# A change to a kernel

A Trainium2 kernel in raw Bass. Each change is traced through the code before it is run; then its result is given, and at the end why.

## The kernel

This version passes the check below. Parts that the changes do not touch are left out, as marked.

~~~python
from contextlib import ExitStack
import concourse.bass as bass
from concourse import mybir
from concourse.alu_op_type import AluOpType as ALU
F32 = mybir.dt.float32
F32R = mybir.dt.float32r
F16 = mybir.dt.float16
BF16 = mybir.dt.bfloat16
F8E5 = mybir.dt.float8e5
I32 = mybir.dt.int32
ACT = mybir.ActivationFunctionType
AX = mybir.AxisListType
P = 128
# ... lines 14 to 16 left out
WT_COLS = 3 * 512
CHUNK_TILES = 12
# ... lines 19 to 28 left out
        for lag, body in stages:
# ... lines 30 to 41 left out
def wait_item(eng, sem, n, back=0, per=1, of=None):
# ... lines 43 to 47 left out
def wait_slot(eng, sem, n, slot, slots, dmas=1):
# ... lines 49 to 51 left out
class Memory:
# ... lines 53 to 58 left out
    def sem(self, name):
        return self.ctx.enter_context(self.nc.semaphore(name))
    def sems(self, name, n):
        return [self.sem(f"{name}{i}") for i in range(n)]
def split_matmul(pe, out, stationary, moving, first, last):
    for n, (a, b) in enumerate(HIHI_HILO_LOHI):
        mm = pe.matmul(out, stationary[a], moving[b], start=first and n == 0, stop=last and n == 2)
    return mm
def ticks(n_ticks, stages):
    for t in range(n_ticks):
        for lag, count, body in stages:
            if 0 <= t - lag < count:
                body(t - lag)
def weight_place(W, i):
    c, kind, j = i // CHUNK_TILES, i % CHUNK_TILES // 4, i % 4
    at = kind * 512 + j * P
    return [w[:, c % 2, :, at:at + P] for w in W]
def attend(nc, io, shared, W):
    B, S, D = io["x"].shape
    ST, DB = S // P, D // P
    NX, NL, RING = 5, 4, 6
    NW = 2 * CHUNK_TILES
    NS = 512 // BLOCK
    with ExitStack() as ctx:
        m = Memory(nc, ctx)
        X = m.sbuf("x_tiles", [P, NX, ST, D])
        C = m.sbuf("ctx_tiles", [P, 2, ST, D])
        CT = m.sbuf("ctx_transposed", [P, DB, S])
        Q = m.sbuf("q", [P, ST, D])
        Qp = [m.sbuf(f"q_{s}", [P, ST, D], F32R) for s in ("hi", "lo")]
        Kp = [m.sbuf(f"k_{s}", [P, 2, ST, D], F32R) for s in ("hi", "lo")]
        Vp = [m.sbuf(f"vT_{s}", [P, 2, DB, S], F32R) for s in ("hi", "lo")]
        Ep = [m.sbuf(f"exp_{s}", [P, RING, D], F32R) for s in ("hi", "lo")]
        L = m.sbuf("w_tiles", [P, NL, 512])
# ... lines 93 to 109 left out
        cw_rows, summ = Q[0:2 * B, 0], Q[0:B, 1]
# ... lines 111 to 117 left out
        x_loaded, x_stored = m.sems("x_loaded", 3), m.sems("x_stored", 2)
        c_loaded, ct_loaded = m.sems("c_loaded", 2), m.sem("ct_loaded")
        w_loaded = m.sems("w_loaded", NL)
# ... lines 121 to 126 left out
        q_ready, qhi_ready, qlo_ready = m.sem("q_ready"), m.sem("qhi_ready"), m.sem("qlo_ready")
        khi_ready, klo_ready = m.sem("khi_ready"), m.sem("klo_ready")
        vhi_ready, vlo_ready = m.sem("vhi_ready"), m.sem("vlo_ready")
# ... lines 130 to 134 left out
        w_turned, w_hi, w_lo = m.sem("w_turned"), m.sem("w_hi"), m.sem("w_lo")
# ... lines 136 to 142 left out
        x_out = shared["x1"].rearrange("(b t p) d -> b p t d", p=P, t=ST)
        w_in = io["w_tiles"].rearrange("(i p) d -> i p d", p=P)
        gates, ident = shared["gates"], shared["ident"]
# ... lines 146 to 157 left out
        def _(sp):
            def load_x(n):
                if n >= NX:
                    sp.wait_ge(x_stored[(n - NX) % 2], loaded_at(n - NX, 2))
# ... lines 162 to 172 stand in the diff
                    sp.wait_ge(w_turned, i - NL + 1)
                sp.dma_start(L[:, i % NL], w_in[i]).then_inc(w_loaded[i % NL], 16)
            def const(dst, src, loaded=consts_loaded):
                sp.dma_start(dst, src).then_inc(loaded, 16)
# ... lines 177 to 183 left out
            load_w(0)
            load_w(1)
            load_ct(0)
            load_c(1)
            const(gates[:, 0:2], io["g_xattn"].rearrange("(a n) -> a n", a=1).to_broadcast([P, 2]))
            const(gates[:, 2:4], io["g_ffn"].rearrange("(a n) -> a n", a=1).to_broadcast([P, 2]))
            load_w(2)
            load_x(2)
            load_w(3)
            next_w = NL
            for t in range(T_ALL):
                while next_w < min(NW, w_first(t + 2)):
                    load_w(next_w)
                    next_w += 1
                if 3 <= t + 2 < B:
                    load_x(t + 2)
                if 1 <= t - 1 < B:
                    load_ct(t - 1)
# ... lines 202 to 208 stand in the diff
                if t == B // 2:
                    const(WinT[:], io["W_inT"].rearrange("(e p) n -> p e n", p=P), projections_loaded)
                    const(bin_[:], io["b_in"], projections_loaded)
# ... lines 212 to 214 left out
            sp.dma_start(shared["summary"], summ).then_inc(summary_stored, 16)
# ... lines 216 to 219 left out
        def _(pool):
            pool.memset(ident[:], 0.0).then_inc(const_order, 1)
            pool.memset(shared["minus_half"][:], -0.5).then_inc(const_order, 1)
# ... lines 223 to 227 left out
            def rstd_of(n):
# ... lines 229 to 234 left out
                own_wait(pool, shared["passed_pool"])
                pool.tensor_scalar(veps[:], mv[:, h, :, 1], LN_EPS, float(D), ALU.add, ALU.mult).then_inc(rstd_order, 1)
                pool.tensor_scalar(minus_mean[:], mv[:, h, :, 0], -1.0, None, ALU.mult).then_inc(rstd_order, 1)
                pool.wait_ge(rstd_order, n * 3 + 2)
                pool.tensor_tensor(rstd[:, h], veps[:], shared["minus_half"][:, 0:ST], ALU.pow).then_inc(rstd_order, 1)
                pool.wait_ge(rstd_order, n * 3 + 3)
                pool.tensor_tensor(shift[:, h], minus_mean[:], rstd[:, h], ALU.mult).then_inc(shift_ready, 1)
# ... lines 242 to 255 stand in the diff
                pool.tensor_tensor(w, w, A[:, i % 2], ALU.subtract).then_inc(w_sub, 1)
                pool.wait_ge(w_sub, i + 1)
                wb = w.rearrange("p (k i) -> p k i", i=BLOCK)
                pool.tensor_tensor(wb, wb, w_scale[:, i % NL].unsqueeze(2).to_broadcast([P, NS, BLOCK]),
                                   ALU.mult).then_inc(w_back, 1)
            rstd_of(0)
            for t in range(T_ALL):
# ... lines 263 to 268 left out
                if at_tick(t - 1, 1) is not None:
# ... lines 270 to 272 left out
                if at_tick(t, 0) is not None:
                    w_values(at_tick(t, 0))
        @block.scalar
        def _(act):
            act.wait_ge(consts_loaded, 16 * CONSTS)
            act.activation(gates[:], gates[:], ACT.Tanh).then_inc(gates_ready, 1)
            act.activation(keep[0:1, 1:2], keep[0:1, 0:1], ACT.Sigmoid).then_inc(keep_ready, 1)
            def k_hi(n):
# ... lines 281 to 283 left out
                    act.wait_ge(cw_added, n - 1)
                act.activation(Kp[0][:, h], C[:, h], ACT.Copy).then_inc(khi_ready, 1)
            def norm(n, t):
# ... lines 287 to 293 stand in the diff
                act.wait_ge(q_ready, (n + 1) * ST)
                if n:
                    act.wait_ge(scores_ready, n * DB)
                act.activation(Qp[0][:], Q[:], ACT.Copy).then_inc(qhi_ready, 1)
# ... lines 298 to 302 left out
            def e_hi(n, e):
                h, at = n % 2, n * DB + e
                act.wait_ge(rz_ready, n * 2 + e // 2 + 1)
                if at >= RING:
                    before, k = divmod(at - RING, DB)
# ... lines 308 to 311 left out
                act.activation(Ep[0][:, at % RING], pS[e][:], ACT.Copy, scale=rz[:, h, e:e + 1]).then_inc(ehi_ready, 1)
            def v_hi(n):
# ... lines 314 to 317 left out
                act.activation(Vp[0][:, h], CT[:], ACT.Copy).then_inc(vhi_ready, 1)
            def w_absolute(i):
# ... lines 320 to 322 left out
                act.activation(A[:, i % 2], L[:, i % NL], ACT.Abs, scale=ROUNDER_GAIN).then_inc(w_abs, 1)
            def w_high(i):
                act.wait_ge(w_turned, i + 1)
                act.activation(weight_place(W, i)[0], pT[:].rearrange("p (k i) -> p k i", i=P), ACT.Copy).then_inc(w_hi, 1)
            for t in range(T_ALL):
# ... lines 328 to 345 left out
                if at_tick(t, 0) is not None:
# ... lines 347 to 356 left out
        def _(dve):
# ... lines 358 to 363 left out
            def norm_aggregate(n):
                if n >= 2:
                    dve.wait_ge(shift_ready, n - 1)
                for k in range(ST):
                    dve.wait_ge(stats_ready, n * ST + k + 1)
                    own_wait(dve, shared["passed_dve"])
# ... lines 370 to 373 left out
            def inverse_sums(n, pair):
                h = n % 2
                dve.wait_ge(exps_ready, n * DB + pair * 2 + 2)
                own_wait(dve, shared["passed_dve"])
                dve.reciprocal(rz[:, h, pair * 2:pair * 2 + 2], zsum[:, h, pair * 2:pair * 2 + 2]).then_inc(rz_ready, 1)
            def e_lo(n, e):
                h, at = n % 2, n * DB + e
                dve.wait_ge(ehi_ready, at + 1)
                dve.scalar_tensor_tensor(out=Ep[1][:, at % RING], in0=pS[e][:], scalar=rz[:, h, e:e + 1],
                                         in1=Ep[0][:, at % RING].bitcast(F32), op0=ALU.mult,
                                         op1=ALU.subtract).then_inc(elo_ready, 1)
# ... lines 385 to 389 left out
            def w_values(i):
# ... lines 391 to 395 left out
                dve.tensor_scalar(scale, scale, 1.0 / FP8_MAX, SCALE_MIN, ALU.mult, ALU.max).then_inc(w_order, 1)
# ... lines 397 to 399 left out
                dve.tensor_tensor(w, w, rinv.unsqueeze(2).to_broadcast([P, NS, BLOCK]), ALU.mult).then_inc(w_order, 1)
            def w_round(i):
# ... lines 402 to 404 left out
                dve.tensor_tensor(L[:, i % NL], L[:, i % NL], A[:, i % 2], ALU.add).then_inc(w_front, 1)
            def w_low(i):
                hi, lo = weight_place(W, i)
                dve.wait_ge(w_hi, i + 1)
                dve.tensor_tensor(lo, pT[:].rearrange("p (k i) -> p k i", i=P), hi.bitcast(F32), ALU.subtract).then_inc(w_lo, 1)
# ... lines 410 to 414 left out
            dve.tensor_tensor_scan(row[:, ::-1], keep[0:1, 1:2].to_broadcast([1, S]), ones[0:1, 0:1].to_broadcast([1, S]),
                                   0.0, ALU.mult, ALU.add).then_inc(row_ready, 1)
            dve.wait_ge(weights_psum, 1)
            dve.tensor_scalar(wcol[:], pT[:, 0:ST], 1.0 / S, None, ALU.mult).then_inc(weights_ready, 1)
# ... lines 419 to 423 left out
            for k in range(ST):
                dve.tensor_tensor(wsel[:, k, 2 * B + 1:2 * B + 2], wcol[:, k:k + 1],
                                  wsel[:, k, 2 * B:2 * B + 1].bitcast(F32), ALU.subtract).then_inc(wsel_ready, 1)
# ... lines 427 to 429 left out
            for t in range(T_ALL):
# ... lines 431 to 437 left out
                if at_tick(t - 2, 1) is not None:
# ... lines 439 to 447 left out
                if at_tick(t, 0) is not None:
# ... lines 449 to 452 left out
                if at_tick(t, 0) is not None:
                    w_round(at_tick(t, 0))
                if at_tick(t - 1, 0) is not None:
                    w_low(at_tick(t - 1, 0))
                if at_tick(t, 1) is not None:
# ... lines 458 to 460 left out
                if at_tick(t, 1) is not None:
                    w_round(at_tick(t, 1))
                if t == B:
# ... lines 464 to 467 left out
                    dve.tensor_scalar(bw[:], bin_[:], sumw[:, 0:1], None, ALU.mult).then_inc(states_ready, 1)
# ... lines 469 to 472 left out
                    dve.tensor_tensor(cw[:], cw[:], halves[:, :, :, 1], ALU.add).then_inc(cw_ready, 1)
                    dve.wait_ge(states_psum, 1)
                    dve.wait_ge(states_ready, 1)
                    for e in range(DB):
                        dve.tensor_scalar(states[:, e], pC[:, e * B:(e + 1) * B], bw[:, e:e + 1], None, ALU.add).then_inc(states_ready, 1)
# ... lines 478 to 480 left out
        def _(pe):
            pe.wait_ge(row_ready, 1)
            for k in range(ST):
                mm = pe.matmul(pT[:, k:k + 1], row[0:1, k * P:(k + 1) * P], ones[0:1, 0:1], start=True, stop=True)
            mm.then_inc(weights_psum, 1)
            pe.wait_ge(weights_ready, 1)
            for k in range(ST):
                mm = pe.matmul(pT[:, 8:9], ones[:], wcol[:, k:k + 1], start=k == 0, stop=k == ST - 1)
# ... lines 489 to 496 stand in the diff
                    for k in range(ST):
                        mm = split_matmul(pe, pS[e][:], [x[:, h, k, e * P:(e + 1) * P] for x in Kp],
                                          [x[:, k] for x in Qp], k == 0, k == ST - 1)
                    mm.then_inc(scores_ready, 1)
            def weigh_ctx(n):
                h, at = n % 2, 2 * B - 2 * n
                if n == 0:
                    pe.wait_ge(wsel_ready, 1 + 2 * ST)
                for k in range(ST):
                    for part in (0, 1):
                        mm = pe.matmul(pC[0:2 * B, :], wsel[:, k, at:at + 2 * B], Kp[part][:, h, k],
                                       start=n == 0 and k == 0 and part == 0, stop=n == B - 1 and k == ST - 1 and part == 1)
# ... lines 509 to 515 stand in the diff
                    for k in range(ST):
                        if e == 0 and n:
                            pe.wait_ge(out_added, (n - 1) * ST + k + 1)
                        mm = split_matmul(pe, pO[k][:], [v[:, h, e, k * P:(k + 1) * P] for v in Vp],
                                          [x[:, at % RING] for x in Ep], e == 0, e == DB - 1)
                        if e == DB - 1:
                            mm.then_inc(out_ready, 1)
                    if e < DB - 1:
                        mm.then_inc(e_used, 1)
            def turn_w(i):
# ... lines 526 to 529 left out
                else:
                    pe.wait_ge(w_lo, i)
                for k in range(DB):
                    mm = pe.transpose(pT[:, k * P:(k + 1) * P], L[:, i % NL, k * P:(k + 1) * P], ident[:])
                mm.then_inc(w_turned, 1)
            for t in range(T_ALL):
# ... lines 536 to 539 left out
                if at_tick(t - 1, 0) is not None:
# ... lines 541 to 543 left out
                if at_tick(t - 1, 1) is not None:
                    turn_w(at_tick(t - 1, 1))
                if t == B:
                    pe.wait_ge(rows_ready, 1)
                    pe.wait_ge(w_lo, NW)
                    for e in range(DB):
                        mm = pe.transpose(pT[:, e * 2 * B:(e + 1) * 2 * B], cw_rows[:, e * P:(e + 1) * P], ident[0:2 * B, 0:2 * B])
                    mm.then_inc(cw_turned, 1)
                    pe.wait_ge(projections_loaded, 16 * 4)
                    pe.wait_ge(cw_ready, 2)
                    for e in range(DB):
                        for h in range(DB):
                            mm = pe.matmul(pC[:, e * B:(e + 1) * B], WinT[:, h, e * P:(e + 1) * P], cw[:, h], start=h == 0, stop=h == DB - 1)
                    mm.then_inc(states_psum, 1)
                    pe.wait_ge(states_ready, 1 + DB)
                    for e in range(DB):
                        pe.matmul(pT[0:B, :], states[:, e], WoutT[:, e], start=e == 0, stop=False)
                    pe.matmul(pT[0:B, :], ones[0:1, 0:B], bout[:], start=False, stop=True).then_inc(summary_psum, 1)
def mx_ffn(nc, io, shared, Ws):
# ... lines 563 to 571 stand in the diff
    with ExitStack() as ctx:
        m = Memory(nc, ctx)
        XR = m.sbuf("x_residual", [P, D])
        XE = m.sbuf("x_quantised", [P, 2, D])
        V = m.sbuf("h_quantised", [P, 2, 512])
        A, A_x, A_w = (m.sbuf(f"{n}_rounders", [P, 512], BF16) for n in ("h", "x", "w2"))
        XT = [m.sbuf(f"xT_{s}", [P, 2, DB, P], F32R) for s in ("hi", "lo")]
        HT = [m.sbuf(f"hT_{s}", [P, KB, P], F32R) for s in ("hi", "lo")]
        L = m.sbuf("w_tiles2", [P, NL, 512])
        stats, mv = m.sbuf("ln_stats2", [P, 6]), m.sbuf("mean_var2", [P, 2])
        veps, minus_mean = m.sbuf("var_eps2", [P, 1]), m.sbuf("minus_mean2", [P, 1])
        rstd, shift = m.sbuf("rstd2", [P, 1]), m.sbuf("minus_mean_rstd2", [P, 1])
        h_scale, x_scale, w_scale = m.sbuf("h_scales", [P, 2, NS]), m.sbuf("x_scales", [P, 2, NS]), m.sbuf("w_scales2", [P, NL, NS])
        rinv = m.sbuf("scale_inverses", [P, 3, NS])
        pG = [m.psum(f"pGate{i}") for i in range(2)]
# ... lines 587 to 593 stand in the diff
        rstd_order, shift_ready = m.sem("rstd_order2"), m.sem("shift_ready2")
        normed = m.sem("normed")
        x_order, x_abs, x_max, x_front, x_sub, x_deq = (m.sem(f"x2_{n}") for n in ("order", "abs", "max", "front", "sub", "deq"))
        x_turned, x_hi, x_lo = m.sem("x_turned"), m.sem("x_hi"), m.sem("x_lo")
        gu_ready, silu_ready, h_ready = m.sem("gate_up_ready"), m.sem("silu_ready"), m.sem("h_ready")
        h_order, h_abs, h_max, h_front, h_sub, h_deq = (m.sem(f"h2_{n}") for n in ("order", "abs", "max", "front", "sub", "deq"))
        h_turned, h_hi, h_lo = m.sem("h_turned"), m.sem("h_hi"), m.sem("h_lo")
        w_order, w_abs, w_max, w_front, w_sub, w_deq = (m.sem(f"w2_{n}") for n in ("order", "abs", "max", "front", "sub", "deq"))
        w_turned, w_hi, w_lo = m.sem("w2_turned"), m.sem("w2_hi"), m.sem("w2_lo")
        down_done, y_added = m.sem("down_done"), m.sem("y_added")
        block = ctx.enter_context(nc.Block())
# ... lines 605 to 615 stand in the diff
            dve.wait_ge(order, n * 4 + 1)
            dve.tensor_scalar(scale, scale, 1.0 / FP8_MAX, SCALE_MIN, ALU.mult, ALU.max).then_inc(order, 1)
            dve.wait_ge(order, n * 4 + 2)
            dve.reciprocal(inverse, scale).then_inc(order, 1)
            dve.wait_ge(order, n * 4 + 3)
            dve.tensor_tensor(Vb, Vb, inverse.unsqueeze(2).to_broadcast([P, NS, BLOCK]), ALU.mult).then_inc(order, 1)
        def quantise_round(dve, absolute, largest, front, n, V_, A_):
# ... lines 623 to 625 left out
            dve.tensor_tensor(V_, V_, A_, ALU.add).then_inc(front, 1)
        def quantise_back(pool, front, sub, deq, n, V_, A_, scale):
            Vb = V_.rearrange("p (k i) -> p k i", i=BLOCK)
            pool.wait_ge(front, n + 1)
            pool.tensor_tensor(V_, V_, A_, ALU.subtract).then_inc(sub, 1)
            pool.wait_ge(sub, n + 1)
            pool.tensor_tensor(Vb, Vb, scale.unsqueeze(2).to_broadcast([P, NS, BLOCK]), ALU.mult).then_inc(deq, 1)
        @block.sync
        def _(sp):
            def load_early(v):
                if v >= 2:
# ... lines 637 to 650 stand in the diff
                for part in (0, 1):
# ... lines 652 to 661 stand in the diff
                if n >= NL:
                    sp.wait_ge(w_turned, n - NL + 1)
                sp.dma_start(L[:, n % NL], w_in[i]).then_inc(w_loaded[n % NL], 16)
            load_early(0)
            load_early(1)
            load_w(FIRST_W)
            load_w(FIRST_W + 1)
            load_residual(0)
            for u in range(first, last):
                if u % 2 and 0 <= (u + 1) // 2 < NT:
# ... lines 672 to 691 stand in the diff
                mm.then_inc(turned, 1)
            def pX_free():
                if user:
                    pe.wait_ge(*user.pop())
            def turn_x(v):
                pe.wait_ge(x_deq, v + 1)
                pX_free()
                turn(pX, XE[:, v % 2], x_turned)
                user.append((x_lo, v + 1))
            def turn_w(i):
                n = i - FIRST_W
                pe.wait_ge(w_deq, n + 1)
                pX_free()
# ... lines 705 to 726 stand in the diff
                if u:
# ... lines 728 to 742 stand in the diff
                    turn_h(u - 3)
                if 0 <= u - 4 < NU:
                    down(u - 4)
                if u % 2 and 0 <= (u + 1) // 2 < NT:
                    turn_x((u + 1) // 2)
                if 0 <= u < NU:
                    gate_up(u)
                if w_at(u, 2) is not None:
                    turn_w(w_at(u, 2))
        @block.scalar
        def _(act):
            def silu(u):
                act.wait_ge(gu_ready, u + 1)
# ... lines 756 to 758 left out
            def h_high(u):
                act.wait_ge(h_turned, u + 1)
                if u:
                    act.wait_ge(down_done, u)
                act.activation(HT[0][:], pH[:].rearrange("p (k i) -> p k i", i=P), ACT.Copy).then_inc(h_hi, 1)
# ... lines 764 to 768 left out
            def norm(v):
                act.wait_ge(shift_ready, v + 1)
                act.activation(XE[:, v % 2], XE[:, v % 2], ACT.Identity, bias=shift[:, 0:1], scale=rstd[:, 0:1]).then_inc(normed, 1)
            def x_absolute(v):
                act.wait_ge(x_order, (v + 1) * 4)
                if v:
                    act.wait_ge(x_sub, v)
                act.activation(A_x[:], XE[:, v % 2], ACT.Abs, scale=ROUNDER_GAIN).then_inc(x_abs, 1)
# ... lines 777 to 783 stand in the diff
                n = i - FIRST_W
                act.wait_ge(w_order, (n + 1) * 4)
                if n:
                    act.wait_ge(w_sub, n)
                act.activation(A_w[:], L[:, n % NL], ACT.Abs, scale=ROUNDER_GAIN).then_inc(w_abs, 1)
            def w_high(i):
                act.wait_ge(w_turned, i - FIRST_W + 1)
                act.activation(weight_place(Ws[1], i)[0], pX[:].rearrange("p (k i) -> p k i", i=P), ACT.Copy).then_inc(w_hi, 1)
            for u in range(first, last):
                if 0 <= u - 1 < NU:
                    silu(u - 1)
                if w_at(u, 3) is not None:
                    w_high(w_at(u, 3))
                if 0 <= u - 3 < NU:
                    h_high(u - 3)
                if u % 2 and 0 <= (u + 3) // 2 < NT:
                    norm((u + 3) // 2)
                if 0 <= u - 1 < NU:
                    h_absolute(u - 1)
                if u % 2 and 0 <= (u + 1) // 2 < NT:
                    x_high((u + 1) // 2)
                if u % 2 and 0 <= (u + 3) // 2 < NT:
                    x_absolute((u + 3) // 2)
                if w_at(u, 0) is not None:
                    w_absolute(w_at(u, 0))
        @block.vector
        def _(dve):
            def norm_stats(v):
                dve.wait_ge(xe_loaded[v % 2], 16 * (v // 2 + 1))
                if v:
                    dve.wait_ge(shift_ready, v)
                dve.bn_stats(stats[:], XE[:, v % 2]).then_inc(stats_ready, 1)
                dve.wait_ge(stats_ready, v + 1)
                own_wait(dve, shared["passed_dve"])
                dve.bn_aggr(mv[:], stats[:]).then_inc(mv_ready, 1)
            def x_values(v):
                dve.wait_ge(normed, v + 1)
                quantise_front(dve, x_order, v, XE[:, v % 2], x_scale[:, v % 2], rinv[:, 1])
            def x_round(v):
                quantise_round(dve, x_abs, x_max, x_front, v, XE[:, v % 2], A_x[:])
            def x_low(v):
                dve.wait_ge(x_hi, v + 1)
                dve.tensor_tensor(XT[1][:, v % 2], pX[:].rearrange("p (k i) -> p k i", i=P),
                                  XT[0][:, v % 2].bitcast(F32), ALU.subtract).then_inc(x_lo, 1)
            def hidden(u):
                V_ = V[:, u % 2]
                dve.wait_ge(silu_ready, u + 1)
                dve.tensor_tensor(V_, V_, pU[u % 2][:], ALU.mult).then_inc(h_ready, 1)
# ... lines 832 to 835 left out
            def h_low(u):
                dve.wait_ge(h_hi, u + 1)
                dve.tensor_tensor(HT[1][:], pH[:].rearrange("p (k i) -> p k i", i=P), HT[0][:].bitcast(F32),
                                  ALU.subtract).then_inc(h_lo, 1)
            def w_values(i):
                n = i - FIRST_W
                dve.wait_ge(w_loaded[n % NL], 16 * (n // NL + 1))
                quantise_front(dve, w_order, n, L[:, n % NL], w_scale[:, n % NL], rinv[:, 2])
            def w_round(i):
                n = i - FIRST_W
                quantise_round(dve, w_abs, w_max, w_front, n, L[:, n % NL], A_w[:])
            def w_low(i):
                hi, lo = weight_place(Ws[1], i)
# ... lines 849 to 858 stand in the diff
                if 0 <= u - 1 < NU:
                    hidden(u - 1)
                if 0 <= u - 3 < NU:
                    h_low(u - 3)
                if 0 <= u - 1 < NU:
                    h_round(u - 1)
                if u % 2 == 0:
                    if 0 <= (u + 2) // 2 < NT:
# ... lines 867 to 879 stand in the diff
                    w_round(w_at(u, 1))
        @block.gpsimd
        def _(pool):
            def rstd_of(v):
# ... lines 884 to 887 left out
                own_wait(pool, shared["passed_pool"])
                pool.tensor_scalar(veps[:], mv[:, 1:2], LN_EPS, None, ALU.add).then_inc(rstd_order, 1)
                pool.tensor_scalar(minus_mean[:], mv[:, 0:1], -1.0, None, ALU.mult).then_inc(rstd_order, 1)
                pool.wait_ge(rstd_order, v * 3 + 2)
                pool.tensor_tensor(rstd[:], veps[:], shared["minus_half"][:, 0:1], ALU.pow).then_inc(rstd_order, 1)
                pool.wait_ge(rstd_order, v * 3 + 3)
                pool.tensor_tensor(shift[:], minus_mean[:], rstd[:], ALU.mult).then_inc(shift_ready, 1)
            for u in range(first, last):
                if 0 <= u - 1 < NU:
                    quantise_back(pool, h_front, h_sub, h_deq, u - 1, V[:, (u - 1) % 2], A[:], h_scale[:, (u - 1) % 2])
                if u % 2 == 0:
                    v = (u + 2) // 2
                    if 0 <= v < NT:
                        quantise_back(pool, x_front, x_sub, x_deq, v, XE[:, v % 2], A_x[:], x_scale[:, v % 2])
                    if 0 <= (u + 4) // 2 < NT:
                        rstd_of((u + 4) // 2)
                if w_at(u, 1) is not None:
                    n = w_at(u, 1) - FIRST_W
                    quantise_back(pool, w_front, w_sub, w_deq, n, L[:, n % NL], A_w[:], w_scale[:, n % NL])
def fp4_ffn(nc, io, shared, Wp, out):
    B = shared["summary"].shape[0]
    T, D = shared["x2"].shape
    F = io["fp4_inner"]
    DB, FB = D // P, F // P
    GT = 512 // P
    NG = T // (GT * P)
    GB = B // NG
    U = 2
    RING = 3
    USES = FB * DB + GT
    assert USES % RING == 0
    BLOCK_COLS = 2 * DB * P + D
    CH = 512
# ... lines 921 to 924 left out
    with ExitStack() as ctx:
# ... lines 926 to 932 left out
        Z = m.sbuf("z_group", [P, GT, D])
        summ = m.sbuf("summary_bc", [P, GB, D])
        gamma, beta = m.sbuf("gamma_bc", [P, D]), m.sbuf("beta_bc", [P, D])
        XT = [m.sbuf(f"x3T_{s}", [P, U, DB, GT * P], F32R) for s in ("hi", "lo")]
# ... lines 937 to 939 left out
        HT = [m.sbuf(f"h3_{s}", [P, 2, GT * P], F32R) for s in ("hi", "lo")]
# ... lines 941 to 946 left out
        pY = [m.psum(f"p3Y{i}") for i in range(GT)]
        shift_loaded = m.sem("shift_loaded")
        words_loaded, scales_loaded = m.sems("words_loaded", 2), m.sems("scales_loaded", 2)
# ... lines 950 to 955 left out
        x_loaded, stored = m.sems("x3_loaded", U), m.sems("x3_stored", U)
# ... lines 957 to 960 left out
        x_turned, x_hi, x_lo = m.sem("x3_turned"), m.sem("x3_hi"), m.sem("x3_lo")
        gu_ready, silu_ready, h_ready = m.sem("gu3_ready"), m.sem("silu3_ready"), m.sem("h3_ready")
        h_hi, h_lo, down_done = m.sem("h3_hi"), m.sem("h3_lo"), m.sem("down3_done")
        squared, meps_ready, rrms_ready, grms_ready = (m.sem(n) for n in ("squared", "meps_r", "rrms_r", "grms_r"))
        y_added = m.sem("y3_added")
        block = ctx.enter_context(nc.Block())
        gates, minus_half = shared["gates"], shared["minus_half"]
        x_in = shared["x2"].rearrange("(g t p) d -> g p t d", p=P, t=GT)
        x_out = out.rearrange("b (t p) d -> (b t) p d", p=P).rearrange("(g t) p d -> g p t d", t=GT)
        def gate_w(part, g, b, up):
            at = b * 2 * CH + g * P if part else b * BLOCK_COLS + (up * DB + g) * P
# ... lines 972 to 978 left out
        def parity(slot, b):
# ... lines 980 to 1000 left out
        def _(sp):
# ... lines 1002 to 1051 left out
        def _(dve):
# ... lines 1053 to 1158 left out
            def add_y(n, slot):
                wait_item(dve, rrms_ready, n)
                dve.tensor_scalar(grms[:], rrms[:], gates[:, 3:4], None, ALU.mult).then_inc(grms_ready, 1)
                wait_item(dve, grms_ready, n)
                for t in range(GT):
                    dve.scalar_tensor_tensor(out=X[:, slot, t], in0=pY[t][:], scalar=grms[:, t:t + 1], in1=X[:, slot, t],
                                             op0=ALU.mult, op1=ALU.add).then_inc(y_added, 1)
# ... lines 1166 to 1183 left out
        def _(pool):
# ... lines 1185 to 1208 left out
            def w_lo(i):
# ... lines 1210 to 1228 left out
        def _(act):
# ... lines 1230 to 1258 left out
            def w_hi(i):
# ... lines 1260 to 1278 left out
        def _(pe):
            def gate(n, slot, b, groups):
# ... lines 1281 to 1285 left out
                for g in groups:
# ... lines 1287 to 1291 left out
                    for part in (0, 1):
                        mm = pe.matmul(ring(b * DB + g)[:], gate_w(0, g, b, 0), XT[part][:, slot, g],
                                       start=part == 0, stop=part == 1)
                    mm.then_inc(group_ready, 1)
            def up(n, slot, b):
# ... lines 1297 to 1303 left out
                for g in range(DB):
                    mm = split_matmul(pe, pU[:], [gate_w(s, g, b, 1) for s in (0, 1)],
                                      [x[:, slot, g] for x in XT], g == 0, g == DB - 1)
                mm.then_inc(gu_ready, 1)
            def down(n, slot, b, tiles):
# ... lines 1309 to 1311 left out
                for t in tiles:
                    if b == 0:
                        wait_item(pe, y_added, n, back=1, per=GT, of=t)
                    mm = split_matmul(pe, pY[t][:], [x[:, h, t * P:(t + 1) * P] for x in HT],
# ... lines 1316 to 1318 left out
            def turn(n, slot):
                wait_item(pe, normed, n, per=3)
                for t in range(GT):
# ... lines 1322 to 1327 left out
                    for g in range(DB):
                        mm = pe.transpose(bank[:, g * P:(g + 1) * P], Z[:, t, g * P:(g + 1) * P], shared["ident"][:])
# ... lines 1330 to 1348 left out
def fp4_layer(nc, io, shared, out):
    D, F = shared["x2"].shape[1], io["fp4_inner"]
# ... lines 1351 to 1355 left out
def build(nc, io, out, debug=None):
    B, S, D = io["x"].shape
    T = B * S
    with ExitStack() as ctx:
        m = Memory(nc, ctx)
        shared = {
            "gates": m.sbuf("tanh_gates", [P, 4]), "ident": m.sbuf("identity", [P, P]),
            "minus_half": m.sbuf("minus_half", [P, 4]),
            **{f"passed_{e}": m.sem(f"passed_{e}") for e in ("sp", "dve", "pool")},
            "x1": nc.dram_tensor("x_after_attention", [T, D], F32, kind="Internal").ap(),
            "xm": nc.dram_tensor("x_after_half_ffn", [T, D], F32, kind="Internal").ap(),
            "x2": nc.dram_tensor("x_after_mx_ffn", [T, D], F32, kind="Internal").ap(),
            "xT": [nc.dram_tensor(f"x_quantisedT_{s}", [T // P, P, D], F32, kind="Internal").ap() for s in ("hi", "lo")],
            "summary": nc.dram_tensor("summary", [B, D], F32, kind="Internal").ap(),
        }
        with ExitStack() as weights:
            w = Memory(nc, weights)
            W = [[w.sbuf(f"mx_w{pair}_{s}", [P, 2, 4, WT_COLS], F32R, side="right") for s in ("hi", "lo")] for pair in range(1)]
# ... lines 1374 to 1377 left out
def kernel(**inputs):
# ... lines 1379 to 1382 left out
    D = a["x"].shape[-1]
# ... lines 1384 to 1413 left out
~~~

## The check

Each version is built for the chip and then run in the instruction-level simulator with its race detector on. The run must end, and the outputs must be finite and agree with the reference within bounds. A version can fail by a data race, a semaphore race, a deadlock, NaN or inf, wrong values, a read of memory that it has not written, or a refusal by the build. The simulator fills memory that was never written with NaN and refuses most reads of bytes that still belong to an earlier tile.

## Change 1, to the kernel above

~~~diff
--- before.py
+++ after.py
@@ -162,11 +162,11 @@
                 sp.dma_start(X[:, n % NX], x_in[n]).then_inc(x_loaded[n % 3], 16)
             def load_c(n):
                 if n >= 2:
-                    sp.wait_ge(klo_ready, n - 1)
+                    sp.wait_ge(klo_ready, (n - 1) * ST)
                 sp.dma_start(C[:, n % 2], c_in[n]).then_inc(c_loaded[n % 2], 16)
             def load_ct(n):
                 if n >= 1:
-                    sp.wait_ge(vlo_ready, n)
+                    sp.wait_ge(vlo_ready, n * 2)
                 sp.dma_start(CT[:], ct_in[n]).then_inc(ct_loaded, 16)
             def load_w(i):
                 if i >= NL:
@@ -202,7 +202,7 @@
                 if 2 <= t + 2 < B:
                     load_c(t + 2)
                 if t == B:
-                    sp.wait_ge(klo_ready, B)
+                    sp.wait_ge(klo_ready, B * ST)
                     const(WoutT, io["W_outT"].rearrange("(e p) n -> p e n", p=P), projections_loaded)
                 if 0 <= t - 2 < B:
                     store_x(t - 2)
@@ -242,14 +242,17 @@
             def k_lo(n):
                 h = n % 2
                 pool.wait_ge(khi_ready, n + 1)
-                pool.tensor_tensor(Kp[1][:, h], C[:, h], Kp[0][:, h].bitcast(F32), ALU.subtract).then_inc(klo_ready, 1)
+                for k in range(ST):
+                    pool.tensor_tensor(Kp[1][:, h, k], C[:, h, k], Kp[0][:, h, k].bitcast(F32), ALU.subtract).then_inc(klo_ready, 1)
             def q_lo(n):
                 pool.wait_ge(qhi_ready, n + 1)
-                pool.tensor_tensor(Qp[1][:], Q[:], Qp[0][:].bitcast(F32), ALU.subtract).then_inc(qlo_ready, 1)
+                for k in range(ST):
+                    pool.tensor_tensor(Qp[1][:, k], Q[:, k], Qp[0][:, k].bitcast(F32), ALU.subtract).then_inc(qlo_ready, 1)
             def v_lo(n):
                 h = n % 2
                 pool.wait_ge(vhi_ready, n + 1)
-                pool.tensor_tensor(Vp[1][:, h], CT[:], Vp[0][:, h].bitcast(F32), ALU.subtract).then_inc(vlo_ready, 1)
+                for half in (slice(0, 2), slice(2, 4)):
+                    pool.tensor_tensor(Vp[1][:, h, half], CT[:, half], Vp[0][:, h, half].bitcast(F32), ALU.subtract).then_inc(vlo_ready, 1)
             def w_values(i):
                 w = L[:, i % NL]
                 pool.wait_ge(w_front, i + 1)
@@ -287,7 +290,7 @@
                 h = n % 2
                 act.wait_ge(shift_ready, n + 1)
                 if n:
-                    act.wait_ge(qlo_ready, n)
+                    act.wait_ge(qlo_ready, n * ST)
                 act.activation(Q[:, t], X[:, n % NX, t], ACT.Identity, bias=shift[:, h, t:t + 1],
                                scale=rstd[:, h, t:t + 1]).then_inc(q_ready, 1)
             def q_hi(n):
@@ -489,8 +492,8 @@
             mm.then_inc(weights_psum, 1)
             def scores(n):
                 h = n % 2
-                pe.wait_ge(klo_ready, n + 1)
-                pe.wait_ge(qlo_ready, n + 1)
+                pe.wait_ge(klo_ready, (n + 1) * ST)
+                pe.wait_ge(qlo_ready, (n + 1) * ST)
                 for e in range(DB):
                     if n:
                         pe.wait_ge(elo_ready, (n - 1) * DB + e + 1)
@@ -509,7 +512,7 @@
                 mm.then_inc(cw_added, 1)
             def out(n):
                 h = n % 2
-                pe.wait_ge(vlo_ready, n + 1)
+                pe.wait_ge(vlo_ready, (n + 1) * 2)
                 for e in range(DB):
                     at = n * DB + e
                     pe.wait_ge(elo_ready, at + 1)
@@ -563,9 +566,17 @@
     D = shared["x1"].shape[1]
     T = shared["x1"].shape[0]
     NT, DB, KB = T // P, D // P, 512 // P
-    NV = 2 * NT
-    NU = 2 * NV
-    HALF = NU // 2
+    EARLY = NT // 2
+    visits = [(t, (0, 1)) for t in range(NT)]
+    visits += [(t, (2,)) for t in range(EARLY)] + [(t, (2, 3)) for t in range(EARLY, NT)] + [(t, (3,)) for t in range(EARLY)]
+    NV = len(visits)
+    units = [(v, c) for v, (_, chunks) in enumerate(visits) for c in chunks]
+    NU = len(units)
+    first_unit = [units.index((v, chunks[0])) for v, (_, chunks) in enumerate(visits)]
+    last_unit = [units.index((v, chunks[-1])) for v, (_, chunks) in enumerate(visits)]
+    visit_ending = {u: v for v, u in enumerate(last_unit)}
+    source_visit = [max((w for w in range(v) if visits[w][0] == t), default=None) for v, (t, _) in enumerate(visits)]
+    final_visit = [all(w <= v for w in range(NV) if visits[w][0] == t) for v, (t, _) in enumerate(visits)]
     NS = 512 // BLOCK
     FIRST_W, LAST_W = 2 * CHUNK_TILES, 4 * CHUNK_TILES
     NL = 2
@@ -587,7 +598,7 @@
         pU = [m.psum(f"pUp{i}") for i in range(2)]
         pY = [m.psum(f"pY{i}") for i in range(2)]
         pH, pX = m.psum("pHT"), m.psum("pXT")
-        xe_loaded, xr_loaded, xr_stored = m.sems("xe_loaded", 2), m.sem("xr_loaded"), m.sem("xr_stored")
+        xe_loaded, xr_loaded, xr_stored = m.sems("xe_loaded", 2), m.sems("xr_loaded", 2), m.sems("xr_stored", 2)
         xt_loaded, xt_stored = m.sems("xt_loaded", 2), m.sems("xt_stored", 2)
         w_loaded = m.sems("w2_loaded", NL)
         stats_ready, mv_ready = m.sem("stats_ready2"), m.sem("mv_ready2")
@@ -605,11 +616,17 @@
         gates, ident = shared["gates"], shared["ident"]
         w_in = io["w_tiles"].rearrange("(i p) d -> i p d", p=P)
         first, last = -4, NU + 6
-        def rows(v):
-            return slice(v % NT * P, (v % NT + 1) * P)
+        def rows(t):
+            return slice(t * P, (t + 1) * P)
+        def residual(v):
+            return XR[:] if v < NT else XE[:, v % 2]
+        def times(v):
+            return 16 * (v // 2 + 1)
+        W_SPAN = first_unit[NT + EARLY] - 4
+        w_base = {i: (i - FIRST_W) * W_SPAN // (LAST_W - FIRST_W) for i in range(FIRST_W, LAST_W)}
+        w_tile_at = {u: i for i, u in w_base.items()}
         def w_at(u, lag):
-            i = FIRST_W + (u - lag) // 2
-            return i if (u - lag) % 2 == 0 and FIRST_W <= i < LAST_W else None
+            return w_tile_at.get(u - lag)
         def quantise_front(dve, order, n, V_, scale, inverse):
             Vb = V_.rearrange("p (k i) -> p k i", i=BLOCK)
             dve.tensor_reduce(scale, Vb, AX.X, ALU.max, apply_absolute_value=True).then_inc(order, 1)
@@ -637,14 +654,20 @@
                     sp.wait_ge(x_turned, v - 1)
                 sp.dma_start(XE[:, v % 2], shared["x1"][rows(v), :]).then_inc(xe_loaded[v % 2], 16)
             def load_residual(v):
-                if v:
-                    sp.wait_ge(xr_stored, 16 * v)
+                if 1 <= v < NT:
+                    sp.wait_ge(xr_stored[(v - 1) % 2], times(v - 1))
+                elif v >= NT + 2:
+                    sp.wait_ge(xr_stored[v % 2], times(v - 2))
+                elif v >= NT:
+                    sp.wait_ge(x_turned, NT)
+                if v >= NT:
+                    sp.wait_ge(xr_stored[source_visit[v] % 2], times(source_visit[v]))
                 source = shared["x1"] if v < NT else shared["xm"]
-                sp.dma_start(XR[:], source[rows(v), :]).then_inc(xr_loaded, 16)
+                sp.dma_start(residual(v), source[rows(visits[v][0]), :]).then_inc(xr_loaded[v % 2], 16)
             def store_residual(v):
                 sp.wait_ge(y_added, v + 1)
-                target = shared["xm"] if v < NT else shared["x2"]
-                sp.dma_start(target[rows(v), :], XR[:]).then_inc(xr_stored, 16)
+                target = shared["x2"] if final_visit[v] else shared["xm"]
+                sp.dma_start(target[rows(visits[v][0]), :], residual(v)).then_inc(xr_stored[v % 2], 16)
             def spill(v):
                 sp.wait_ge(x_hi, v + 1)
                 sp.wait_ge(x_lo, v + 1)
@@ -652,10 +675,10 @@
                     sp.dma_start(shared["xT"][part][v].rearrange("p (k i) -> p k i", i=P), XT[part][:, v % 2].bitcast(F32))\
                         .then_inc(xt_stored[v % 2], 16)
             def reload(v):
-                sp.wait_ge(gu_ready, 2 * (v - 2) + 2)
+                sp.wait_ge(gu_ready, last_unit[v - 2] + 1)
                 sp.wait_ge(xt_stored[v % 2], 16 * NT)
                 for part in (0, 1):
-                    sp.dma_start(XT[part][:, v % 2].bitcast(F32), shared["xT"][part][v % NT].rearrange("p (k i) -> p k i", i=P))\
+                    sp.dma_start(XT[part][:, v % 2].bitcast(F32), shared["xT"][part][visits[v][0]].rearrange("p (k i) -> p k i", i=P))\
                         .then_inc(xt_loaded[v % 2], 16)
             def load_w(i):
                 n = i - FIRST_W
@@ -672,20 +695,24 @@
                     if (u + 1) // 2 + 2 < NT:
                         load_early((u + 1) // 2 + 2)
                     spill((u + 1) // 2)
-                if u % 2 == 0:
-                    if NT <= u // 2 + 1 < NV:
-                        reload(u // 2 + 1)
-                    if 0 <= (u - 6) // 2 < NV:
-                        store_residual((u - 6) // 2)
-                        if (u - 6) // 2 + 1 < NV:
-                            load_residual((u - 6) // 2 + 1)
-                    i = w_at(u, 2)
-                    if i is not None and i + NL < LAST_W:
-                        load_w(i + NL)
-            sp.wait_ge(xr_stored, 16 * NV)
+                v = visit_ending.get(u - 1)
+                if v is not None and NT <= v + 2 < NV:
+                    reload(v + 2)
+                v = visit_ending.get(u - 5)
+                if v is not None:
+                    if v >= NT - 2 and v + 2 < NV:
+                        load_residual(v + 2)
+                    store_residual(v)
+                    if v + 1 < NT:
+                        load_residual(v + 1)
+                i = w_at(u, 2)
+                if i is not None and i + NL < LAST_W:
+                    load_w(i + NL)
+            for parity in (0, 1):
+                sp.wait_ge(xr_stored[parity], times(NV - 2 + (NV + parity) % 2))
         @block.tensor
         def _(pe):
-            user = []
+            user, seen = [], set()
             def turn(target, source, turned):
                 for k in range(DB):
                     mm = pe.transpose(target[:, k * P:(k + 1) * P], source[:, k * P:(k + 1) * P], ident[:])
@@ -705,22 +732,23 @@
                 turn(pX, L[:, n % NL], w_turned)
                 user.append((w_lo, n + 1))
             def gate_up(u):
-                v, c = u // 2, u % 2
-                W = Ws[u // HALF]
-                if c == 0 and v < NT:
+                v, c = units[u]
+                W = Ws[c // 2]
+                if u == first_unit[v] and v < NT:
                     pe.wait_ge(x_hi, v + 1)
                     pe.wait_ge(x_lo, v + 1)
-                elif c == 0:
+                elif u == first_unit[v]:
                     pe.wait_ge(xt_loaded[v % 2], 32 * ((v - NT) // 2 + 1))
-                if u in (HALF, HALF + 1):
-                    pe.wait_ge(w_hi, (c + 1) * CHUNK_TILES)
-                    pe.wait_ge(w_lo, (c + 1) * CHUNK_TILES)
+                if c >= 2 and c not in seen:
+                    seen.add(c)
+                    pe.wait_ge(w_hi, (c - 1) * CHUNK_TILES)
+                    pe.wait_ge(w_lo, (c - 1) * CHUNK_TILES)
                 if u >= 2:
                     pe.wait_ge(h_ready, u - 1)
                 for out, at in ((pG[u % 2], 0), (pU[u % 2], 512)):
                     for k in range(DB):
                         mm = split_matmul(pe, out[:], [x[:, v % 2, k] for x in XT],
-                                          [w[:, c, k, at:at + 512] for w in W], k == 0, k == DB - 1)
+                                          [w[:, c % 2, k, at:at + 512] for w in W], k == 0, k == DB - 1)
                 mm.then_inc(gu_ready, 1)
             def turn_h(u):
                 pe.wait_ge(h_deq, u + 1)
@@ -728,15 +756,15 @@
                     pe.wait_ge(h_lo, u)
                 turn(pH, V[:, u % 2], h_turned)
             def down(u):
-                v, c = u // 2, u % 2
-                W = Ws[u // HALF]
+                v, c = units[u]
+                W = Ws[c // 2]
                 pe.wait_ge(h_hi, u + 1)
                 pe.wait_ge(h_lo, u + 1)
-                if c == 0 and v >= 2:
+                if u == first_unit[v] and v >= 2:
                     pe.wait_ge(y_added, v - 1)
                 for k in range(KB):
-                    mm = split_matmul(pe, pY[v % 2][:], [h[:, k] for h in HT], [w[:, c, k, 1024:1536] for w in W],
-                                      c == 0 and k == 0, c == 1 and k == KB - 1)
+                    mm = split_matmul(pe, pY[v % 2][:], [h[:, k] for h in HT], [w[:, c % 2, k, 1024:1536] for w in W],
+                                      u == first_unit[v] and k == 0, u == last_unit[v] and k == KB - 1)
                 mm.then_inc(down_done, 1)
             for u in range(first, last):
                 if 0 <= u - 3 < NU:
@@ -777,7 +805,7 @@
             def x_high(v):
                 act.wait_ge(x_turned, v + 1)
                 if v >= 2:
-                    act.wait_ge(gu_ready, 2 * (v - 2) + 2)
+                    act.wait_ge(gu_ready, last_unit[v - 2] + 1)
                     act.wait_ge(xt_stored[v % 2], 32 * (v // 2))
                 act.activation(XT[0][:, v % 2], pX[:].rearrange("p (k i) -> p k i", i=P), ACT.Copy).then_inc(x_hi, 1)
             def w_absolute(i):
@@ -849,10 +877,10 @@
                 dve.wait_ge(w_hi, i - FIRST_W + 1)
                 dve.tensor_tensor(lo, pX[:].rearrange("p (k i) -> p k i", i=P), hi.bitcast(F32), ALU.subtract).then_inc(w_lo, 1)
             def add_y(v):
-                dve.wait_ge(down_done, 2 * v + 2)
-                dve.wait_ge(xr_loaded, 16 * (v + 1))
-                dve.scalar_tensor_tensor(out=XR[:], in0=pY[v % 2][:], scalar=gates[:, 2:3],
-                                         in1=XR[:], op0=ALU.mult, op1=ALU.add).then_inc(y_added, 1)
+                dve.wait_ge(down_done, last_unit[v] + 1)
+                dve.wait_ge(xr_loaded[v % 2], times(v))
+                dve.scalar_tensor_tensor(out=residual(v), in0=pY[v % 2][:], scalar=gates[:, 2:3],
+                                         in1=residual(v), op0=ALU.mult, op1=ALU.add).then_inc(y_added, 1)
             for u in range(first, last):
                 if w_at(u, 3) is not None:
                     w_low(w_at(u, 3))
@@ -867,13 +895,13 @@
                         x_round((u + 2) // 2)
                     if 0 <= (u + 4) // 2 < NT:
                         norm_stats((u + 4) // 2)
-                    if 0 <= (u - 6) // 2 < NV:
-                        add_y((u - 6) // 2)
                 else:
                     if 0 <= (u + 3) // 2 < NT:
                         x_values((u + 3) // 2)
                     if 0 <= (u + 1) // 2 < NT:
                         x_low((u + 1) // 2)
+                if u - 5 in visit_ending:
+                    add_y(visit_ending[u - 5])
                 if w_at(u, 0) is not None:
                     w_values(w_at(u, 0))
                 if w_at(u, 1) is not None:
~~~

### Trace

1. Hunks in order.
 - `load_c`, `load_ct`, and `t == B`: SP thresholds on `klo_ready` and `vlo_ready` become multiples of ST and 2.
 - `k_lo`, `q_lo`, `v_lo`: one GpSimd subtract becomes ST, ST and two, over slices of Kp, Qp, Vp.
 - `norm`, `scores`, `out`: matching thresholds.
 - `mx_ffn` header: `visits`, `units`, `first_unit`, `last_unit`, `visit_ending`, `source_visit`, `final_visit`.
 - Semaphores: `xr_loaded` and `xr_stored` become pairs.
 - `rows`, `residual`, `times`, `w_base`, `w_at`: residuals of late visits move from XR into XE, and weight tiles are re-spaced.
 - `load_residual`, `store_residual`, `reload`: new waits and sources (x1, xm, x2, xT).
 - SP loop: calls keyed on visit ends; the tail waits on both parities.
 - `gate_up`, `down`: chunk and visit indices, flags into pG, pU, pY.
 - `x_high`, `add_y`, DVE loop: thresholds and calls moved.

2. Split subtracts. For n = 0, `k_lo` raises `klo_ready` to ST, and `scores(0)` waits `(n + 1) * ST` = ST. For a middle n = 3, the total is 4*ST and the wait is 4*ST. `load_c(n)` needs item n-2, that is (n-1)*ST. `load_ct(n)` waits n*2, both halves of all n earlier items. The last wait, B*ST, equals the total. Could the slices depend on each other across GpSimd cores? Each reads C, Q or CT and the hi part, made by ScalarE and waited on through `khi_ready`, `qhi_ready` or `vhi_ready`; none reads another slice's output. The operands are SBUF, so GpSimd may use them. Every printed wait matches. The other waits in `k_hi` and `v_hi` are left out.

3. Visit tables. NV = NT + EARLY + (NT-EARLY) + EARLY = 2*NT + EARLY. With NT even, EARLY = NT/2. Taking NT = 32 as an illustration: visits 0..31 hold chunks 0,1 (units 0..63); visits 32..47 hold chunk 2 (units 64..79); visits 48..63 hold chunks 2,3 (units 80..111); visits 64..79 hold chunk 3 (units 112..127). NU = 128, as before. Each tile receives four chunks. `final_visit` is true from visit 48 on, so x2 is written once per tile.

4. Weight schedule at that size. W_SPAN = 80-4 = 76; tile k has base k*76//24: 0, 3, 6, ..., 34 (k = 11), 72 (k = 23). Bases are distinct, so `w_tile_at` loses none. Chunk 2 is first needed at unit 64, after tile 11 finishes at tick 37. Chunk 3 is first needed at unit 81, after tick 75. Turning at odd ticks now occurs beside `turn_x`; does pX stay ordered? `pX_free` waits on whichever user was last appended, x_lo or w_lo. The PE order is `turn_x`, `gate_up`, `turn_w`, and the DVE performs `x_low` in the same tick and `w_low` in the next. That closes. B is not printed, so distinctness for another B is not settled here.

5. PE. `gate_up(64)`: v = 32, c = 2, W = Ws[1], wait `w_hi` >= 12. `units[81]` = (48, 3): wait 24. `down(64)`: first and last unit of its visit, so start and stop fall in one pass, and `y_added` >= 31 covers visit 30, the previous user of pY[0]. For one-unit visits, `down(uu)` runs at tick uu+4 and needs visit v-2, ended by uu-2 and added by tick uu+3. No cycle there.

6. `reload`. For v = 32: `gu_ready` >= `last_unit[30] + 1` = 62, and `xt_stored[0]` >= 16*32 = 512, equal to 16 spills of two DMAs at 16. `gate_up` waits `xt_loaded[0]` >= 32, both parts. The next reload of that slot waits on visit 32's matmuls. Closed.

7. Residuals in the first pass. `load_residual(1)` waits `xr_stored[0]` >= times(0) = 16; the store of visit 0 precedes it on SP, because the loop issues `store_residual(v)` and then `load_residual(v + 1)`. XR is thus reused safely.

8. Residuals moving into XE. At the end of visit 30, SP calls `load_residual(32)` before `store_residual(30)`. It takes `elif v >= NT`: `x_turned` >= 32, so every quantised XE tile has been read by PE. The source is visit 0, `xr_stored[0]` >= 16, already stored. It passes. At the end of visit 31, `load_residual(33)` waits `x_turned` and `xr_stored[1]` >= 16; it passes, then visit 31 is stored.

9. Next call. At the end of visit 32 (tick 69) the SP runs
 `if v >= NT - 2 and v + 2 < NV: load_residual(v + 2)`
 and only then `store_residual(v)`. Argument 34 meets `elif v >= NT + 2: sp.wait_ge(xr_stored[v % 2], times(v - 2))`, which is `xr_stored[0]` >= times(32) = 16*17 = 272. Which stores have raised `xr_stored[0]`? Visits 0, 2, ..., 30: sixteen stores, 256. Could some other instruction add 16? Only `store_residual` increments `xr_stored`, and the store of visit 32 sits after this wait in SP's own stream. The wait can never be met.

10. Independence from NT. For any even NT the same call needs NT/2+1 stores of even parity, with NT/2 issued. NV exceeds NT+2. An odd NT gives the same relation, since `times(NT)` counts visit NT itself.

11. Consequences. SP stops; later `reload` calls are never issued. PE then waits on `xt_loaded` for a visit whose operands never come, DVE waits in `add_y(34)` for the load that SP never issues, and ScalarE and GpSimd starve behind them. The end of `mx_ffn` is not reached.

12. Does a race come earlier? `add_y(32)` touches XE[0] after `xr_loaded[0]` >= times(32) = 272: seventeen loads of even parity including 32, so it is ordered. Visit 32's store to xm would follow the read of xm by the same visit. Nothing printed before tick 69 is unordered.

13. Forecast: the split subtracts, visit tables and reloads hold. The load of visit NT+2 waits for the store of visit NT, which is queued behind it on the same engine. This cycle is certain on every schedule, so the run should hang in the second pass of `mx_ffn`.

Verdict before the run: it deadlocks (chance of passing: 3 in 100).

### Result

The version failed with a semaphore race.

~~~text
SemaphoreRace: DVE (I-14219) waits for semaphore $164 xr_loaded0 >= 256, which can be met by SP (I-3863) (incremented it to 256) and also by SP (I-3876) (incremented it to 272): on hardware the wait may pass after either.
~~~

## Trying a fix

`add_y(30)` on DVE waits for `xr_loaded[0]` at `times(30)` = 256, so NT is 32 and the increment to 272 is `load_residual(32)`. The changed SP loop issues that load before `store_residual(30)`, the call that waits for `y_added` >= 31. Its own waits, `x_turned` and `xr_stored[0]` >= 16, order it after neither the wait of `add_y(30)` nor the arrival of load 30. `load_residual(33)` has the same slip against `add_y(31)`, and from visit 32 this order is the cycle of step 9. The load must follow the `y_added` wait: storing first supplies that for every visit. Stores 31 and 33 also increment `xr_stored[1]` with no wait for store 31 itself between them, and load 63 waits for 256 there; waiting for store v - 2 from v = NT orders them directly.

~~~diff
--- before.py
+++ after.py
@@ -657,7 +657,6 @@
                 if 1 <= v < NT:
                     sp.wait_ge(xr_stored[(v - 1) % 2], times(v - 1))
-                elif v >= NT + 2:
+                elif v >= NT:
                     sp.wait_ge(xr_stored[v % 2], times(v - 2))
-                elif v >= NT:
                     sp.wait_ge(x_turned, NT)
                 if v >= NT:
@@ -701,7 +700,7 @@
                 v = visit_ending.get(u - 5)
                 if v is not None:
+                    store_residual(v)
                     if v >= NT - 2 and v + 2 < NV:
                         load_residual(v + 2)
-                    store_residual(v)
                     if v + 1 < NT:
                         load_residual(v + 1)
~~~

Each load of visit v + 2 now follows SP's wait for `y_added` >= v + 1, hence the DVE wait on the same parity. Its `xr_stored` threshold counts a store already issued, so the cycle at visit 32 opens. For one-unit visits the load comes by tick unit + 3 and `add_y` at unit + 5, so no new cycle appears. No count or space changes. The remaining risk is a later fault in the second pass that the first one hid. Chance of passing: 86 in 100.

The patched version passed the check.

The run confirms that storing first, with the added `xr_stored` wait, clears the race and step 9's cycle; the patched version was not run on a chip. By the printed code the swap cures both. The other hunk adds more order than a chip needs: load 35's wait for 272 already counts stores 31 and 33, ahead of load 63's. It gives up the overlap of loads 32 and 33 into XE with the stores of XR.

## Why change 1 failed

A wait must not be open to an increment that is ordered neither after it nor after the increments it counts; the check's message applies that rule. Before the change, each residual load followed the previous visit's store on SP, and that store's `y_added` wait kept it behind `add_y`.

On a chip the race could put wrong values into `xm`, though the cycle of step 9 would still keep the run from ending. The Trainium skill's DMA page says that two DMAs in flight on one semaphore can fill the count before the first has landed; here `add_y(30)` could then read stale XR. No run on a chip shows it.

The trace in hindsight. Step 12 is wrong: "Nothing printed before tick 69 is unordered." It tested `add_y(32)` against 272 and never `add_y(30)` against 256. Step 8 had already set down that `load_residual(32)` runs before `store_residual(30)`, then closed with "It passes" after checking only that XE was free and the source stored. The printed `y_added` wait inside `store_residual` and the shared `xr_loaded[v % 2]` would have shown the race at tick 66.

Steps 9 and 10 hold on a recount. That hang was not reached in the failing run, because the race was reported first. The patched version does not have it, since it issues the store of visit 32 before the wait that counts it.

To carry over. When a load is moved ahead of the store that used to precede it, list the waits that store carried, and check whether the load's increment can now meet a consumer's earlier wait on the same semaphore, as well as whether its buffer is free.
